# A change to a kernel

A Trainium2 kernel in Tile for eight cores. Each change is traced through the code before it is run; then its result is given, and at the end why.

## The inputs

From the reference program:

~~~python
kernel_name = 'mk_adj_preln_d1_adj_r2_580e47'
_drawn_inputs = setup_float32
def setup_float32(seed: int=0):
    np.random.seed(seed)
    _w = jnp.asarray
    def _rec_inputs():
        import jax
        import jax.numpy as jnp
        _gk = jax.random.key(0)
        x = -9.806e-05 + 1 * jax.random.normal(jax.random.fold_in(_gk, 1), (2048, 128), jnp.float32)
        _a = jax.random.bernoulli(jax.random.fold_in(_gk, 2), 0.0078125, (2048, 2048))
        _a = jnp.logical_or(_a, jnp.eye(2048, dtype=bool))
        _af = _a.astype(jnp.float32)
        _af = _af * jax.random.uniform(jax.random.fold_in(_gk, 3), (2048, 2048), jnp.float32, 0.05, 1)
        adj = _af
        return (x, adj)
    x, adj = _rec_inputs()
    def _L0_gnn_setup():
        import jax, jax.numpy as jnp
        import numpy as np
        N_NODE = 2048
        N_FEA_IN = 128
        N_FEA_OUT = 128
        key = jax.random.key(0)
        k_x, k_a, k_w, k_att = jax.random.split(key, 4)
        stdv_w = 1.0 / np.sqrt(N_FEA_OUT)
        stdv_a = 1.0 / np.sqrt(2 * N_FEA_OUT)
        X = jax.random.normal(k_x, (N_NODE, N_FEA_IN), dtype=jnp.float32)
        A = jax.random.uniform(k_a, (N_NODE, N_NODE), dtype=jnp.float32)
        W = jax.random.uniform(k_w, (N_FEA_IN, N_FEA_OUT), minval=-stdv_w, maxval=stdv_w, dtype=jnp.float32)
        a = jax.random.uniform(k_att, (1, 2 * N_FEA_OUT), minval=-stdv_a, maxval=stdv_a, dtype=jnp.float32)
        return {'X': X, 'A': A, 'W': W, 'a': a}
    _L0_gnn_all = _L0_gnn_setup()
    _L0_gnn_in = {k: v for k, v in _L0_gnn_all.items() if k in ('W', 'a')}
    del _L0_gnn_all
    return {'x': x, 'adj': adj, 'L0_gnn_W': _L0_gnn_in['W'], 'L0_gnn_a': _L0_gnn_in['a']}
def setup_float32(seed=0):
    import zlib
    import numpy as np
    out = dict(_drawn_inputs(seed))
    spreads = {}
    factors = {}
    for name, (base, spread) in spreads.items():
        noise = np.random.default_rng([zlib.crc32(name.encode()), seed]).standard_normal(out[name].shape)
        drawn = base * np.exp(spread * noise) if base else spread * noise
        out[name] = jnp.asarray(drawn.astype(out[name].dtype))
    for name, factor in factors.items():
        out[name] = (out[name] * factor).astype(out[name].dtype)
    return out
def setup_inputs():
    return {k: jnp.asarray(v).astype(jnp.bfloat16) for k, v in setup_float32(0).items()}
~~~

## The kernel

This version passes the check below.

~~~python
import concourse.bass as bass
from concourse import mybir
from concourse.libnrt import PhysicalAddress, get_dma_mask_from_physical, logical_to_physical_core_id
from concourse.masks import make_identity
A = mybir.AluOpType
AF = mybir.ActivationFunctionType
BF = mybir.dt.bfloat16
F32 = mybir.dt.float32
GROUPS = [list(range(8))]
CORES = ("core_a", "core_b", "hbm")
def input_shard_spec():
    return {"x": (CORES, None), "adj": (CORES, None)}
def kernel(tc, ins, outs):
    nc = tc.nc
    x, adj, W, a = ins["x"], ins["adj"], ins["L0_gnn_W"], ins["L0_gnn_a"]
    out = outs[0]
    NT = 16
    with (
        tc.sbuf_pool(name="sb", bufs=1) as p,
        tc.sbuf_pool(name="wk", bufs=3) as wk,
        tc.tile_pool(name="ps", bufs=1, space=bass.MemoryType.PSUM) as pp,
        tc.manual_schedule(),
    ):
        nc.scalar.preload_act_table_set("natural_log_exp_and_others")
        xs = p.tile([128, 2, 128], BF, name="xs")
        nc.sync.dma_start(out=xs[:].rearrange("p k f -> p (k f)"), in_=x.rearrange("(p k) f -> p (k f)", k=2))
        wt = p.tile([128, 128], BF, name="wt")
        nc.sync.dma_start(out=wt[:], in_=W[:, :])
        ar = p.tile([1, 256], BF, name="ar")
        nc.gpsimd.dma_start(out=ar[:], in_=a[:, :])
        adjv = adj.rearrange("(p k) i -> p k i", k=2)
        an = {(k, c): p.tile([128, 512], BF, name="an%d_%d" % (k, c)) for k in range(2) for c in range(4)}
        def load(k, c):
            w = 256 if (k, c) in ((1, 0), (1, 1)) else 512
            for s in range(0, 512, w):
                nc.sync.dma_start(out=an[k, c][:, s : s + w], in_=adjv[:, k, c * 512 + s : c * 512 + s + w])
        for k, c in [(0, 0), (0, 1), (0, 2), (0, 3), (1, 0), (1, 1), (1, 2)]:
            load(k, c)
        warm = p.tile([128, 128], BF, name="warm")
        nc.vector.memset(warm[:], 0.0)
        def pieces(r):
            if r == 3:
                return [slice(0, 256)]
            if r < 4:
                return [slice(0, 128), slice(128, 256)]
            return [slice(c, c + 64) for c in (0, 128, 64, 192)]
        slots = [range(0, 1), range(1, 3), range(3, 6), range(6, 8)]
        O = [p.tile([128, len(rs), 256], BF, name="O%d" % i) for i, rs in enumerate(slots)]
        for o in O:
            nc.vector.memset(o[:], 0.0)
        ident = p.tile([128, 128], BF, name="ident")
        make_identity(nc, ident[:])
        epst = p.tile([128, 1], F32, name="epst")
        nc.gpsimd.memset(epst[:], 1e-5)
        neg1 = p.tile([128, 1], F32, name="neg1")
        nc.gpsimd.memset(neg1[:], -1.0)
        one1 = p.tile([1, 1], BF, name="one1")
        nc.gpsimd.memset(one1[:], 1.0)
        sall = p.tile([128, NT, 3], F32, name="sall")
        Qb = sall[:].bitcast(BF)[:, :, 4]
        Qbc = p.tile([128, 2048], BF, name="Qbc")
        def col(t):
            return t % 8 * 2 + t // 8
        XW = p.tile([128, NT, 128], BF, name="XW")
        B0 = [p.tile([128, 8, 64], BF, name="B0_%d" % h) for h in range(2)]
        B1 = [p.tile([128, 8, 64], BF, name="B1_%d" % h) for h in range(2)]
        with tc.collective(
            replica_groups=GROUPS, shared_outs=[sall[:], Qbc[:, 1024:], XW[:], B0[0][:], B0[1][:], B1[0][:], B1[1][:], *(o[:] for o in O)], sems=7
        ) as cc:
            def bcast(k, dst, src):
                inc = cc.remote_dma_broadcast_einops(dst, src, remote_sem=cc.sems[k], repeat="R p f -> S p R f")
                cc.wait_inc(cc.sems[k], inc, acquire=[dst])
            psd = pp.tile([128, 128], F32, name="psd", tag="b")
            def spin(n, psd):
                for _ in range(n):
                    nc.tensor.matmul(psd[:], warm[:], warm[:], start=True, stop=True)
            AT = p.tile([128, NT, 256], BF, name="AT")
            psAs = {}
            def tpose(k, c, qs=range(4)):
                g = 2 * k + c // 2
                if g not in psAs:
                    psAs[g] = pp.tile([128, 8, 128], BF, name="psA", tag=["t3", "m1", "b1", "m0"][g])
                anv = an[k, c][:].rearrange("p (r q m) -> p r q m", q=128, m=2)
                for q in qs:
                    nc.tensor.transpose(psAs[g][:, c % 2 * 4 + q, :], anv[:, q // 2, :, q % 2], ident[:])
            def tevac(g, copy):
                copy(out=AT[:, g % 2 * 8 : g % 2 * 8 + 8, g // 2 * 128 : g // 2 * 128 + 128], in_=psAs[g][:])
            st = p.tile([128, 2, 6], F32, name="st")
            mv = p.tile([128, 2, 2], F32, name="mv")
            hb = [p.tile([128, 128], BF, name="hb%d" % t) for t in range(2)]
            hT = [p.tile([128, 128], BF, name="hT%d" % t) for t in range(2)]
            wT = p.tile([128, 128], BF, name="wT")
            acol = p.tile([128, 2], BF, name="acol")
            wa = p.tile([128, 2], BF, name="wa")
            rstd = p.tile([128, 2], F32, name="rstd")
            lnv = p.tile([128, 2], F32, name="lnv")
            pay = p.tile([128, 2, 3], F32, name="pay")
            nc.gpsimd.memset(pay[:], 0.0)
            so = pay[:, :, 0:2]
            Qo = pay[:].bitcast(BF)[:, :, 4]
            mean1 = p.tile([128, 1], F32, name="mean1")
            junk = p.tile([128, 128], BF, name="junk")
            nc.scalar.activation(out=junk[:], in_=xs[:, 1, :], func=AF.Copy, scale=-1 / 128, accum_out=mean1[:])
            nc.scalar.activation(out=hb[1][:], in_=xs[:, 1, :], func=AF.Relu, bias=mean1[:])
            for t in range(2):
                nc.vector.bn_stats(out=st[:, t, :], in_=xs[:, t, :])
            nc.vector.bn_aggr(out=mv[:, 0, :], in_=st[:, 0, :])
            nc.vector.tensor_scalar(
                out=hb[0][:], in0=xs[:, 0, :], scalar1=mv[:, 0, 0:1], scalar2=0.0, op0=A.subtract, op1=A.max
            )
            nc.vector.bn_aggr(out=mv[:, 1, :], in_=st[:, 1, :])
            spin(20, psd)
            psw = pp.tile([128, 128], BF, name="psw", tag="m0")
            nc.tensor.transpose(psw[:], wt[:], ident[:])
            nc.scalar.copy(out=wT[:], in_=psw[:])
            pst = [pp.tile([128, 128], BF, name="pst%d" % t, tag=["t0", "t2"][t]) for t in range(2)]
            psa = pp.tile([128, 4], F32, name="psa", tag="m1")
            for h in range(2):
                nc.tensor.matmul(psa[:, h : h + 1], ar[0:1, h * 128 : (h + 1) * 128], one1[:], start=True, stop=True)
            nc.scalar.copy(out=acol[:], in_=psa[:, 0:2])
            nc.scalar.activation(out=lnv[:], in_=mv[:, :, 1], func=AF.Ln, bias=epst[:])
            for t in (1, 0):
                nc.tensor.transpose(pst[t][:], hb[t][:], ident[:])
                nc.vector.tensor_copy(out=hT[t][:], in_=pst[t][:])
            psa2 = pp.tile([128, 4], F32, name="psa2", tag="b1")
            nc.tensor.matmul(psa2[:, 0:2], wT[:], acol[:], start=True, stop=True)
            nc.scalar.copy(out=wa[:], in_=psa2[:, 0:2])
            nc.scalar.activation(out=rstd[:], in_=lnv[:], func=AF.Exp, scale=-0.5)
            tpose(0, 0, range(3))
            psS = pp.tile([128, 2, 2], F32, name="psS", tag="t1")
            for t in (1, 0):
                nc.tensor.matmul(psS[:, t, :], hT[t][:], wa[:], start=True, stop=True)
            nc.vector.tensor_tensor(
                out=so, in0=psS[:], in1=rstd[:].unsqueeze(2).to_broadcast([128, 2, 2]), op=A.mult
            )
            nc.scalar.activation(out=Qo, in_=so[:, :, 0], func=AF.Exp, scale=0.99)
            bcast(0, sall[:].rearrange("p (r k) h -> p r (k h)", k=2), pay[:].rearrange("p k h -> p (k h)"))
            tpose(0, 0, [3])
            nc.vector.memset(an[1, 3][0:1, 0:1], 0.0)
            load(1, 3)
            Po = p.tile([128, 2], BF, name="Po")
            nc.scalar.activation(out=Po[:], in_=so[:, :, 1], func=AF.Exp, scale=0.99)
            E2o = p.tile([128, 2], F32, name="E2o")
            nc.scalar.activation(out=E2o[:], in_=so[:, :, 1], func=AF.Exp, scale=0.01)
            tpose(0, 1)
            tevac(0, nc.vector.tensor_copy)
            tpose(0, 2, [0, 1])
            psQ = pp.tile([128, 128], F32, name="psQ", tag="t2")
            nc.tensor.matmul(psQ[:], Qo[:, 1:2].to_broadcast([128, 128]), ident[:], start=True, stop=True)
            Qs = p.tile([128, 128], BF, name="Qs")
            nc.scalar.copy(out=Qs[:], in_=psQ[:])
            bcast(6, Qbc[:, 1024:].rearrange("p (r f) -> p r f", r=8), Qs[:])
            tpose(0, 2, [2, 3])
            tpose(0, 3)
            tpose(1, 0, [0, 1])
            Qc = p.tile([128, NT], F32, name="Qc")
            Pe = p.tile([128, NT], F32, name="Pe")
            E2 = p.tile([128, NT], F32, name="E2")
            nc.scalar.activation(out=Pe[:], in_=sall[:, :, 1], func=AF.Exp)
            nc.scalar.activation(out=E2[:], in_=sall[:, :, 1], func=AF.Exp, scale=0.01)
            Pd = p.tile([128, 1], F32, name="Pd")
            nc.scalar.activation(out=Pd[:], in_=sall[:, 2, 1:2], func=AF.Exp, scale=0.99)
            for lo, hi, bank, copy in (
                (0, 2, "t0", nc.scalar.copy), (2, 4, "t2", nc.vector.tensor_copy), (4, 8, "t1", nc.scalar.copy)
            ):
                psq = pp.tile([128, 512], F32, name="psq", tag=bank)
                for t in range(lo, hi):
                    nc.tensor.matmul(
                        psq[:, (t - lo) * 128 : (t - lo + 1) * 128], Qb[:, col(t) : col(t) + 1].to_broadcast([128, 128]),
                        ident[:], start=True, stop=True,
                    )
                copy(out=Qbc[:, lo * 128 : hi * 128], in_=psq[:, : (hi - lo) * 128])
            tpose(1, 0, [2, 3])
            tpose(1, 1)
            Pbc = p.tile([128, 256], BF, name="Pbc")
            psp = pp.tile([128, 512], F32, name="psp", tag="b")
            xwo = p.tile([128, 2, 128], BF, name="xwo")
            def prow():
                for k in range(2):
                    nc.tensor.matmul(
                        psp[:, k * 128 : (k + 1) * 128], Po[:, k : k + 1].to_broadcast([128, 128]), ident[:],
                        start=True, stop=True,
                    )
            def xw():
                for t in range(2):
                    nc.tensor.matmul(
                        psp[:, 256 + t * 128 : 384 + t * 128], hT[t][:], wt[:], start=True, stop=True
                    )
            def xwevac():
                for t in range(2):
                    nc.scalar.activation(
                        out=xwo[:, t, :], in_=psp[:, 256 + t * 128 : 384 + t * 128], func=AF.Copy,
                        scale=rstd[:, t : t + 1],
                    )
            G = p.tile([128, NT, 2048], BF, name="G")
            GT = p.tile([128, 2, NT, 128], BF, name="GT")
            order = [(0, 0, 2), (1, 0, 4), (0, 2, 8), (2, 0, 2), (2, 2, 4), (1, 4, 16), (0, 8, 16), (2, 4, 16)]
            order += [(u, 0, 16) for u in range(3, NT)]
            for u, lo, hi in order:
                if (u, lo) == (2, 2):
                    tmp = p.tile([128, 256], F32, name="tmp")
                    nc.scalar.activation(
                        out=tmp[:], in_=Qbc[:, 256:512], func=AF.Relu, scale=Pd[:, 0:1], bias=neg1[:]
                    )
                    nc.scalar.activation(
                        out=G[:, u, 256:512], in_=tmp[:], func=AF.Identity, scale=E2[:, u : u + 1],
                        bias=E2[:, u : u + 1],
                    )
                    continue
                eng = nc.gpsimd if (u, lo) == (2, 0) else nc.vector
                eng.tensor_scalar(
                    out=G[:, u, lo * 128 : hi * 128], in0=Qbc[:, lo * 128 : hi * 128], scalar1=Pe[:, u : u + 1],
                    scalar2=E2[:, u : u + 1], op0=A.mult, op1=A.max,
                )
            psH = {}
            def mains(k, tiles, bank, lo=0, hi=128):
                w = hi - lo
                psm = pp.tile([128, 512], F32, name="psm", tag=bank)
                for u in range(NT):
                    for j, t in enumerate(tiles):
                        nc.tensor.matmul(
                            psm[:, j * w : (j + 1) * w], G[:, u, t * 128 : (t + 1) * 128],
                            AT[:, u, k * 128 + lo : k * 128 + hi],
                            start=u == 0 and j == 0, stop=u == NT - 1, skip_group_check=True,
                        )
                return psm
            class Unit:
                def __init__(self, psm, n, gt, att=None):
                    self.psm, self.n, self.gt = psm[:, :n], n, gt
                    tiles = [wk.tile([128, 512], F32, name=nm) for nm in ("ab", "rc", "sg")]
                    self.ab, self.rc, self.sg = (t[:, :n] for t in tiles)
                    self.att = wk.tile([128, 512], BF, name="att", bufs=11)[:, :n] if att is None else att
                def abs(self):
                    nc.scalar.activation(out=self.ab, in_=self.psm, func=AF.Abs)
                def ln(self):
                    nc.scalar.activation(out=self.rc, in_=self.ab, func=AF.Ln)
                def exp(self):
                    nc.scalar.activation(out=self.rc, in_=self.rc, func=AF.Exp, scale=-2.0)
                def mul(self):
                    nc.vector.tensor_tensor(out=self.sg, in0=self.psm, in1=self.gt, op=A.mult)
                def out(self):
                    nc.vector.scalar_tensor_tensor(
                        out=self.att, in0=self.rc, scalar=3e38, in1=self.sg, op0=A.min, op1=A.mult
                    )
            def gts(k, tiles):
                return GT[:, k, tiles[0] : tiles[-1] + 1, :].rearrange("p a b -> p (a b)")
            def evac(k, tiles, psm):
                un = Unit(psm, len(tiles) * 128, gts(k, tiles))
                for step in (un.abs, un.ln, un.exp, un.mul, un.out):
                    step()
                return un.att
            def bmm(tiles, att, psB, h, first=0):
                for j, t in enumerate(tiles):
                    nc.tensor.matmul(
                        psB[:], att[:, j * 128 : (j + 1) * 128], XW[:, col(t), h * 64 : h * 64 + 64],
                        start=t == first, stop=t == NT - 1, skip_group_check=True,
                    )
            def psB(k, h, tag):
                return pp.tile([128, 64], F32, name="psB%d_%d" % (k, h), tag=tag)
            def hmm(kk, Bh, h, part):
                for k, r in part:
                    if (k, h) not in psH:
                        psH[k, h] = pp.tile([128, 64], F32, name="psH", tag=["t2", "t3", "b", "t1"][2 * k + h])
                    nc.tensor.matmul(
                        psH[k, h][:], AT[:, 2 * r + kk, k * 128 : (k + 1) * 128], Bh(r),
                        start=kk == 0 and r == 0, stop=kk == 1 and r == 7, skip_group_check=True,
                    )
            krs = [(k, r) for k in range(2) for r in range(8)]
            def bout(k, ps, sem, Ball, eng=nc.vector):
                Bs = p.tile([128, 64], BF, name="Bs%d" % sem)
                if eng is nc.scalar:
                    eng.activation(out=Bs[:], in_=ps[:], func=AF.Copy, scale=E2o[:, k : k + 1])
                else:
                    eng.tensor_scalar(out=Bs[:], in0=ps[:], scalar1=E2o[:, k : k + 1], scalar2=None, op0=A.mult)
                bcast(sem, Ball[:], Bs[:])
            g0 = [list(range(c * 4, c * 4 + 4)) for c in range(4)]
            g1 = g0[:2] + [[8, 9, 10], [11, 12], [13], [14], [15]]
            ps0 = [pp.tile([128, 512], F32, name="ps0_%d" % c, tag="t%d" % c) for c in range(4)]
            begun = set()
            prow()
            xw()
            for n, (u, lo, hi) in enumerate(order):
                for t in range(lo, hi):
                    nc.tensor.matmul(
                        ps0[t // 4][:, (t % 4) * 128 : (t % 4 + 1) * 128], G[:, u, t * 128 : (t + 1) * 128],
                        AT[:, u, 0:128], start=t // 4 not in begun, stop=u == NT - 1, skip_group_check=True,
                    )
                    begun.add(t // 4)
                if n == 0:
                    nc.scalar.activation(out=Qc[:], in_=sall[:, :, 0], func=AF.Exp, scale=0.99)
                    nc.scalar.copy(out=Pbc[:], in_=psp[:, :256])
                    tevac(1, nc.scalar.copy)
                    tevac(2, nc.scalar.copy)
                    tpose(1, 2)
                if n == 1:
                    tpose(1, 3)
                    tevac(3, nc.scalar.copy)
                    xwevac()
            bcast(1, XW[:].rearrange("p (r k) f -> p r (k f)", k=2), xwo[:].rearrange("p k f -> p (k f)"))
            for k in range(2):
                for t in range(NT):
                    nc.gpsimd.tensor_scalar(
                        out=GT[:, k, t, :], in0=Pbc[:, k * 128 : (k + 1) * 128], scalar1=Qc[:, col(t) : col(t) + 1],
                        scalar2=1.0, op0=A.mult, op1=A.max,
                    )
            at0 = [evac(0, g0[c], ps0[c]) for c in range(4)]
            m = [mains(1, g1[0], "m0")]
            psB00 = psB(0, 0, "b1")
            bmm(g0[0], at0[0], psB00, 0)
            bmm(g0[1], at0[1], psB00, 0)
            m.append(mains(1, g1[1], "m1"))
            at1 = [evac(1, g1[0], m[0])]
            m.append(mains(1, g1[2], "t0"))
            at1.append(evac(1, g1[1], m[1]))
            m.append(mains(1, g1[3], "t1"))
            at1.append(evac(1, g1[2], m[2]))
            m.append(mains(1, g1[4], "m0"))
            at1.append(evac(1, g1[3], m[3]))
            m.append(mains(1, g1[5], "m1"))
            at1.append(evac(1, g1[4], m[4]))
            ma = mains(1, [15], "t0", 0, 64)
            mb = mains(1, [15], "t1", 64, 128)
            bmm(g0[2], at0[2], psB00, 0)
            bmm(g0[3], at0[3], psB00, 0)
            att15 = wk.tile([128, 512], BF, name="att", bufs=11)
            un = Unit(m[5], 128, gts(1, [14]))
            ua = Unit(ma, 64, GT[:, 1, 15, 0:64], att15[:, 0:64])
            ub = Unit(mb, 64, GT[:, 1, 15, 64:128], att15[:, 64:128])
            for step in (un.abs, un.ln, ua.abs, un.exp, ua.ln, ub.abs, ua.exp, ub.ln, ub.exp, un.mul, ua.mul, un.out):
                step()
            bout(0, psB00, 2, B0[0])
            for step in (ub.mul, ua.out, ub.out):
                step()
            at1 += [un.att, att15]
            psB01 = psB(0, 1, "m1")
            for c in range(4):
                bmm(g0[c], at0[c], psB01, 1)
            bout(0, psB01, 3, B0[1], nc.scalar)
            psB1 = [psB(1, 0, "m0"), psB(1, 1, "t0")]
            for c, h in [(c, 0) for c in range(6)] + [(4, 1), (6, 0)] + [(c, 1) for c in (0, 1, 2, 3, 5, 6)]:
                bmm(g1[c], at1[c], psB1[h], h, [0, 13][h])
            for h in range(2):
                bout(1, psB1[h], 4 + h, B1[h], [nc.vector, nc.scalar][h])
            for h in range(2):
                hmm(0, lambda r: B0[h][:, r, :], h, krs)
            own = O[0][:, 0, :].rearrange("p (k f) -> p k f", k=2)
            for h in range(2):
                hmm(1, lambda r: B1[h][:, r, :], h, krs)
                for k in range(2):
                    fs = slice(h * 64, h * 64 + 64)
                    nc.vector.tensor_tensor(out=own[:, k, fs], in0=psH[k, h][:], in1=xs[:, k, fs], op=A.add)
            for arm in tc.SwitchCoreId([mybir.EngineType.Pool]):
                rank = arm.logical % 8
                base = arm.logical - rank
                phys = [logical_to_physical_core_id(base + r, arm.node_id_4) for r in range(8)]
                masks = [get_dma_mask_from_physical(phys[r], phys[0]) for r in range(8)]
                if rank:
                    dst = PhysicalAddress.from_phys(phys[0])
                    g = next(i for i, rs in enumerate(slots) if rank in rs)
                    for cols in pieces(rank):
                        cc.remote_dma(
                            O[g][:, rank - slots[g][0], cols], O[0][:, 0, cols], remote_sem=cc.sems[[None, 0, 6, 1][g]],
                            pid=dst.pnc, routing_id=dst.rid, dma_engine_mask=masks[rank],
                        )
                else:
                    for g, rs in list(enumerate(slots))[1:]:
                        inc = sum(bin(masks[r]).count("1") * len(pieces(r)) for r in rs)
                        cc.wait_inc(cc.sems[[None, 0, 6, 1][g]], inc, acquire=[O[g][:]])
            outv = out.rearrange("(r p k) f -> p r (k f)", p=128, k=2)
            for g, rs in enumerate(slots):
                nc.sync.dma_start(out=outv[:, rs[0] : rs[-1] + 1, :], in_=O[g][:])
~~~

## The check

Each version is built for the chip and then run in the instruction-level simulator with its race detector on. The run must end, and the outputs must be finite and agree with the reference within bounds. A version can fail by a data race, a semaphore race, a deadlock, NaN or inf, wrong values, a read of memory that it has not written, or a refusal by the build. The simulator fills memory that was never written with NaN and refuses most reads of bytes that still belong to an earlier tile. Tile gives a tile its slot at its first write; tiles of one tag take their slots in the order in which the code first writes them, while other ready work may be reordered; a deadlock over slots is found when the kernel is built. The race detector takes semaphore waits and drains, with what follows from them, as order. Queue order serves between TensorE's matmuls and transposes, except in the row-tile case below; on another engine it does not order a compute instruction's write after an earlier compute instruction's read, whatever the distance. It also counts as data races, when nothing orders them, two engines on one PSUM bank and 32-partition quadrant, reads included; two matmuls from different row tiles of one tiling mode into one bank and quadrant; and two Pool instructions in which different Q7 cores both read or both write the same 16 partitions, the cores being counted from each operand's start partition. A wait on an engine's compute instruction covers its earlier compute instructions. Most reads of SBUF or PSUM bytes last written under another tensor's name are refused, padding included.

## Change 1, to the kernel above

~~~diff
--- before.py
+++ after.py
@@ -296,7 +296,7 @@
                     tpose(1, 3)
                     tevac(3, nc.scalar.copy)
                     xwevac()
-            bcast(1, XW[:].rearrange("p (r k) f -> p r (k f)", k=2), xwo[:].rearrange("p k f -> p (k f)"))
+            bcast(0, XW[:].rearrange("p (r k) f -> p r (k f)", k=2), xwo[:].rearrange("p k f -> p (k f)"))
             for k in range(2):
                 for t in range(NT):
                     nc.gpsimd.tensor_scalar(
~~~

### Trace

1. The diff has one hunk. The broadcast of `xwo` into `XW` takes `cc.sems[0]` instead of `cc.sems[1]`, in both its `remote_sem=` and its `cc.wait_inc`. Shapes, tiles, PSUM banks, pool tags and loop bounds stay; `sems=7` stays.

2. Users of semaphore 0 after the change, in code order: `bcast(0, sall...)` on every core, `bcast(0, XW...)` on every core, then on core 0 only the final gather with `cc.sems[[None, 0, 6, 1][g]]` at g=1 (ranks 1 and 2). Semaphore 1 is left with the gather at g=3 (ranks 6 and 7) alone. Index 0 is in range, and no semaphore keeps a wait without an incrementer, so no count is missing. Deadlock from a lost increment closes.

3. Are the data still right when order holds? `dst` is `XW[:].rearrange("p (r k) f -> p r (k f)", k=2)`, [128, 8, 256], with source [128, 256]; both as before. `XW` stays in `shared_outs`, and `acquire=[dst]` still names it. Each core's wait expects the increments of eight senders (S and R run over 8 cores). Nothing illegal for an operand.

4. Next question: can a second-round increment on semaphore 0 reach core B while B still waits for the first round? The first wait must mean "eight `sall` pieces landed". Suppose A=1, B=0, C=7. B's count holds 7 pieces, C's `sall` piece being late. If A's `XW` piece arrives now, the count equals that of eight pieces and B's wait passes with the rows of `sall` for r=7 not landed. The Trainium skill's DMA page warns of just this: two DMAs in flight sharing one semaphore let the later one's completions fill the earlier one's count.

5. What holds A's second send back? It reads `xwo`, written by `xwevac` on ScalarE from `psp`, which holds `hT[t]` times `wt`; the scale is `rstd`. None of these is remote data. By queue order, though, ScalarE and TensorE earlier pass reads of `sall`: `Pe` from `sall[:, :, 1]`, and the `psq` matmuls from `Qb`. So A has passed its own first wait, having received eight pieces, C's copy to A among them.

6. That shows B and C sent their `sall` pieces. It does not show that C's copy to B landed, nor that B's wait passed. Data dependence alone leaves the case of step 4 open.

7. Could `bcast(6, Qbc[:, 1024:]...)` close it? If both `wait_inc` and the send sit in order on one queue, B sends `Qs` only after its first wait, and A's wait on semaphore 6 precedes A's `XW` send; that chain would order everything. The final arm, under `tc.SwitchCoreId([mybir.EngineType.Pool])`, does hold sends and waits on Pool. The lines that fix the engine of the wait inside `bcast` are not printed.

8. By data, `Qs` is made from `Qo` through `psQ`, local values, and is coded before every reader of `sall`. It therefore looks meant to travel while `sall` is still in flight, which fits a wait that does not hold back the second send. `Qbc[:, 1024:]` is first read by `(1, 4, 16)`, entry 5 of `order`, while `xwevac` comes at n == 1. So no reader of the semaphore-6 data lies before `xwevac` in the printed data flow.

9. Is the gather's reuse of semaphore 0 exposed too? A rank's gather piece needs `psH`, thus `B1` from core 0, and core 0's `B1` came from `G` and `XW` after both earlier waits there. Ordered, so that third use closes; so does semaphore 1 at g=3, whose earlier use is gone. The contrast is plain: the gather has a return from the waiting core, the `XW` send has none by data.

10. Weighing: the first fault met would be the first wait on semaphore 0, which `sall` or `XW` increments can meet: a semaphore race, ahead of any stale `sall` or `XW` read. The only line that could close it is a blocking Pool wait ahead of `bcast(6)`, which the printed lines do not establish. Forecast: a semaphore race, with a real chance of passing through that chain.

Verdict before the run: it fails with a semaphore race (chance of passing: 36 in 100).

### Result

The version failed with a semaphore race.

~~~text
concourse.bass_interp.WorkerRaceCondition: Worker process crashed during simulation: 1 (exit code 1), 2 (exit code 1), 3 (exit code 1), 4 (exit code 1), 5 (exit code 1), 6 (exit code 1), 7 (exit code 1), 8 (exit code 1)
Worker 1 raised bass_rust.SemaphoreRace: core 6 (I-598) increments semaphore 101:collective_0_88 from 18 to 20 and is ordered neither after Activation (I-6701)'s wait for it >= 16 nor after core 5 (I-231) (incremented it to 2), core 0 (I-231) (incremented it to 4), core 6 (I-231) (incremented it to 6), core 2 (I-231) (incremented it to 8), core 4 (I-231) (incremented it to 10), core 3 (I-231) (incremented it to 12), core 1 (I-231) (incremented it to 14), core 7 (I-231) (incremented it to 16), which that wait counted: on hardware it may land first and be what that wait saw instead.
(The other workers' errors are in this exception's `raised`, and on stderr.)
~~~

## Trying a fix

Steps 4 and 6 found it: core 6's 18-to-20 increment fits the `XW` send, the counted 2-to-16 fit `sall`, and the Activation wait likely reads `sall`. Neither `wait_inc` blocks, so step 7's chain is absent; blocking the `sall` and `Qbc` waits supplies it.

~~~diff
--- before.py
+++ after.py
@@ -68,7 +68,7 @@
             replica_groups=GROUPS, shared_outs=[sall[:], Qbc[:, 1024:], XW[:], B0[0][:], B0[1][:], B1[0][:], B1[1][:], *(o[:] for o in O)], sems=7
         ) as cc:
-            def bcast(k, dst, src):
+            def bcast(k, dst, src, block=False):
                 inc = cc.remote_dma_broadcast_einops(dst, src, remote_sem=cc.sems[k], repeat="R p f -> S p R f")
-                cc.wait_inc(cc.sems[k], inc, acquire=[dst])
+                cc.wait_inc(cc.sems[k], inc, acquire=[dst], block_collective=block)
             psd = pp.tile([128, 128], F32, name="psd", tag="b")
             def spin(n, psd):
@@ -135,5 +135,5 @@
             )
             nc.scalar.activation(out=Qo, in_=so[:, :, 0], func=AF.Exp, scale=0.99)
-            bcast(0, sall[:].rearrange("p (r k) h -> p r (k h)", k=2), pay[:].rearrange("p k h -> p (k h)"))
+            bcast(0, sall[:].rearrange("p (r k) h -> p r (k h)", k=2), pay[:].rearrange("p k h -> p (k h)"), True)
             tpose(0, 0, [3])
             nc.vector.memset(an[1, 3][0:1, 0:1], 0.0)
@@ -150,5 +150,5 @@
             Qs = p.tile([128, 128], BF, name="Qs")
             nc.scalar.copy(out=Qs[:], in_=psQ[:])
-            bcast(6, Qbc[:, 1024:].rearrange("p (r f) -> p r f", r=8), Qs[:])
+            bcast(6, Qbc[:, 1024:].rearrange("p (r f) -> p r f", r=8), Qs[:], True)
             tpose(0, 2, [2, 3])
             tpose(0, 3)
~~~

Each core now sends `Qs` only after its eight `sall` pieces, and `XW` only after all eight `Qs` pieces, so every `XW` increment follows the receiver's first count. The gather remains ordered through core 0's `B1`. `Qs` needs no remote data, so no cycle is visible. Counts, tiles and values stay. The remaining risk is how the Pool waits combine with the acquires under `manual_schedule`, a small one. Chance of passing: 87 in 100.

The patched version passed the check.

The run confirms that blocking Pool waits on semaphores 0 and 6 order the shared count; the patched version was not run on a chip. The patch cures the fault and keeps `XW` on `cc.sems[0]`. It gives up an overlap: a core's `Qs` no longer leaves before that core's eight `sall` pieces have landed, and Pool is held before its piece of `G` and the `XW` send. Neither wait was tested alone.

## Why change 1 failed

A `cc.wait_inc` by default only declares a count and holds no engine, a rule settled from the tools' source, so a later send on the same semaphore needs an order of its own, at every receiver, after the first wait or after the increments that this wait counts. The Trainium skill's DMA page gives the same hazard for two DMAs sharing a semaphore. Before the change `XW` used `cc.sems[1]`, so the two broadcasts shared no count.

On a chip the printed code and message show no harm in this order of landing, and only the checker objects; an early `XW` add standing in for a late `sall` piece remains possible by that DMA page, not run.

The trace in hindsight. Steps 4 and 6 decided it: a later send's count can meet the first wait, and data dependence leaves that case open. One sentence of step 7 misleads: the `cc.wait_inc` calls in the final arm are not themselves waits on Pool, because `cc.wait_inc` by default executes nothing inside a Switch arm either. The same rule closes the doubt that step 7 left open about the wait inside `bcast`; the chain it described exists only in the patched version, where both waits block. Step 8's reading, a wait that does not hold back the second send, agrees with that rule. Step 10 names a single blocking wait ahead of `bcast(6)` as what could close the case, but that wait alone orders only the `Qs` send; the `XW` send must also be held until the `Qs` pieces have arrived, which is why the patch blocks on semaphore 6 as well. Step 9 found the gather's reuse of semaphore 0 ordered; the patched version keeps that reuse and passed.

To carry over. When a broadcast is moved onto a semaphore that an earlier broadcast used, check that every sender's second send is ordered, for every receiver, after the receiver's first wait or after the increments that this wait counts, for example through received data or blocking waits; a declared `cc.wait_inc` by itself supplies no such order.
